# A change to a kernel

A Trainium2 kernel in raw Bass. Each change is traced through the code before it is run; then its result is given, and at the end why.

## The inputs

From the reference program:

~~~python
kernel_name = 'mk_adj_preln_d1_adj_r2_53883b'
_drawn_inputs = setup_inputs
def setup_inputs(seed: int=0):
    np.random.seed(seed)
    _w = jnp.asarray
    def _rec_inputs():
        import jax
        import jax.numpy as jnp
        _gk = jax.random.key(seed)
        x = 8.953e-05 + 1 * jax.random.normal(jax.random.fold_in(_gk, 1), (5000, 64), jnp.float32)
        _w = (1.0 + jnp.arange(5000, dtype=jnp.float32)) ** (-0.5)
        _w = _w / _w.mean()
        _pij = jnp.clip(0.0032 * _w[:, None] * _w[None, :], 0.0, 1.0)
        _a = jax.random.uniform(jax.random.fold_in(_gk, 2), (5000, 5000)) < _pij
        _a = jnp.logical_or(_a, jnp.eye(5000, dtype=bool))
        _af = _a.astype(jnp.float32)
        _af = _af * jax.random.uniform(jax.random.fold_in(_gk, 3), (5000, 5000), jnp.float32, 0.05, 1)
        adj = _af
        return (x, adj)
    x, adj = _rec_inputs()
    def _L0_gnn_setup():
        import jax, jax.numpy as jnp
        import numpy as np
        N = 5000
        F = 64
        H = 64
        EPS = 1e-07
        key = jax.random.key(seed)
        k1, k2, k3, k4, k5 = jax.random.split(key, 5)
        x = jax.random.normal(k1, (N, F), dtype=jnp.float32)
        adj_matrix = jax.random.uniform(k2, (N, N), dtype=jnp.float32)
        num_neighbors = jax.random.uniform(k3, (N,), dtype=jnp.float32)
        fc_w = jax.random.normal(k4, (H, 2 * F), dtype=jnp.float32) / np.sqrt(2 * F)
        fc_b = jax.random.normal(k5, (H,), dtype=jnp.float32) * 0.01
        return {'x': x, 'adj_matrix': adj_matrix, 'num_neighbors': num_neighbors, 'fc_w': fc_w, 'fc_b': fc_b}
    _L0_gnn_all = _L0_gnn_setup()
    _L0_gnn_in = {k: v for k, v in _L0_gnn_all.items() if k in ('num_neighbors', 'fc_w', 'fc_b')}
    del _L0_gnn_all
    return {'x': x, 'adj': adj, 'L0_gnn_num_neighbors': _L0_gnn_in['num_neighbors'], 'L0_gnn_fc_w': _L0_gnn_in['fc_w'], 'L0_gnn_fc_b': _L0_gnn_in['fc_b']}
def setup_inputs(seed=0):
    import zlib
    import numpy as np
    out = dict(_drawn_inputs(seed))
    spreads = {}
    factors = {}
    for name, (base, spread) in spreads.items():
        noise = np.random.default_rng([zlib.crc32(name.encode()), seed]).standard_normal(out[name].shape)
        drawn = base * np.exp(spread * noise) if base else spread * noise
        out[name] = jnp.asarray(drawn.astype(out[name].dtype))
    for name, factor in factors.items():
        out[name] = (out[name] * factor).astype(out[name].dtype)
    return out
~~~

## The kernel

This version passes the check below. Lines that stand in the diff are not repeated here, as marked.

~~~python
from contextlib import ExitStack
import numpy as np
import concourse.bass as bass
from concourse import mybir
# ... lines 5 to 320 stand in the diff
                dve.wait_ge(ln_dve, LN_OPS * part + 2)
                nc.vector.tensor_tensor(h_sb[:, t0:t1, :], x_sb[:, t0:t1, :], bcast(mean[:, t0:t1]),
                                        ALU.subtract).then_inc(ln_dve, 1)
# ... lines 324 to 330 stand in the diff
            def normalize(part):
                t0, t1 = PARTS[part]
                dve.wait_ge(ln_act, 2 * part + 2)
                nc.vector.reciprocal(rstd[:, t0:t1], std[:, t0:t1]).then_inc(ln_dve, 1)
                dve.wait_ge(ln_dve, LN_OPS * part + 6)
                nc.vector.tensor_tensor(h_sb[:, t0:t1, :], h_sb[:, t0:t1, :], bcast(rstd[:, t0:t1]),
# ... lines 337 to 479 stand in the diff
    x = np.ascontiguousarray(x)
    n, f = x.shape
    whole = n // P * P
    order = np.concatenate([np.arange(whole).reshape(P, whole // P).T.ravel(), np.arange(whole, n)])
    adj_t = np.asarray(adj)[order][:, order].T
    arrays = {"x": x}
    for g, (first, tiles, _) in enumerate(GROUPS):
        part = adj_t[:, first * P:(first + tiles) * P]
        arrays[f"adj_group{g}"] = np.ascontiguousarray(np.pad(part, ((0, 0), (0, -part.shape[1] % ALIGN))))
    arrays["num_neighbors"] = np.ascontiguousarray(L0_gnn_num_neighbors)
    arrays["fc_t"] = np.ascontiguousarray(np.asarray(L0_gnn_fc_w).T)
    arrays["fc_b"] = np.ascontiguousarray(L0_gnn_fc_b)
    nc = _bacc.Bacc("TRN2", target_bir_lowering=False, num_devices=1)
    ap = {k: nc.dram_tensor(k, v.shape, mybir.dt.from_np(v.dtype), kind="ExternalInput").ap() for k, v in arrays.items()}
    out = nc.dram_tensor("out", (n, f), F32, kind="ExternalOutput").ap()
    gnn_layer(nc, ap["x"], [ap[f"adj_group{g}"] for g in range(len(GROUPS))], ap["num_neighbors"], ap["fc_t"],
              ap["fc_b"], out)
    r = _run(nc, [arrays], core_ids=[0])
    return r.results[0]["out"]
~~~

## The check

Each version is built for the chip and then run in the instruction-level simulator with its race detector on. The run must end, and the outputs must be finite and agree with the reference within bounds. A version can fail by a data race, a semaphore race, a deadlock, NaN or inf, wrong values, a read of memory that it has not written, or a refusal by the build. The simulator fills memory that was never written with NaN and refuses most reads of bytes that still belong to an earlier tile. The race detector takes semaphore waits and drains, with what follows from them, as order. Queue order serves between TensorE's matmuls and transposes, except in the row-tile case below; on another engine it does not order a compute instruction's write after an earlier compute instruction's read, whatever the distance. It also counts as data races, when nothing orders them, two engines on one PSUM bank and 32-partition quadrant, reads included; two matmuls from different row tiles of one tiling mode into one bank and quadrant; and two Pool instructions in which different Q7 cores both read or both write the same 16 partitions, the cores being counted from each operand's start partition. A wait on an engine's compute instruction covers its earlier compute instructions. Most reads of SBUF or PSUM bytes last written under another tensor's name are refused, padding included.

## Change 1, to the kernel above

~~~diff
--- before.py
+++ after.py
@@ -5,316 +5,219 @@
 ALU = mybir.AluOpType
 ACT = mybir.ActivationFunctionType
 F32 = mybir.dt.float32
-F32R = mybir.dt.float32r
 AX_X = mybir.AxisListType.X
-P = 128
-BANK = 512
-BANK_TILES = BANK // P
-RAW = 7
-PLAIN = 4
-SPLITS = RAW - 1
-EXTRA = 3
-HALVES = 3
-PEEL = (10, 24, 10)
-LAST = 1
-ROUND = 8
+LANES = 128
+BLOCK = 512
+RUN = BLOCK // LANES
+HALF = 64
+SLOTS = 4
 LN_EPS = 1e-5
 DIV_EPS = 1e-7
-GROUPS = [(0, 16, 0), (16, 16, 4), (32, 8, 2)]
-ALIGN = 64
+P = 1
+GROUPS = [(0, 2048, 0), (2048, 2048, 2), (4096, 904, 4)]
+ALIGN = 1
 def gnn_layer(nc, x, adj_groups, num_neighbors, fc_t, fc_b, out):
     N, F = x.shape
-    CH = N // P
-    REM = N - CH * P
+    assert F == HALF
+    CH = N // LANES
+    REM = N - CH * LANES
     TILES = CH + 1
-    assert 0 < REM <= 32 and TILES % ROUND == 0 and all((CH - k - LAST) % RAW == 0 for k in PEEL) and 2 * F == P
+    FULL = CH // RUN
+    TAIL_RUN = CH - FULL * RUN
+    TAIL0 = FULL * BLOCK
+    REM0 = CH * LANES
+    assert 0 < REM <= 32 and TAIL_RUN == RUN - 1 and TILES % (2 * RUN) == 0
     G = len(GROUPS)
-    assert sum(g[1] for g in GROUPS) == TILES
-    WIDE = GROUPS[0][1] * P
-    ROUNDS = TILES // ROUND
-    REM_AT = 7
-    SUMS_AT = HALVES - 1
-    TRANSPOSE_AT = {1 + 3 * r: r for r in range(ROUNDS)}
-    HT_AT = {c + HALVES: r for c, r in TRANSPOSE_AT.items()}
-    SELF_AT = {c + 2: r for c, r in TRANSPOSE_AT.items()}
-    SELF_OUT_AT = {c + HALVES: r for c, r in SELF_AT.items()}
-    NEIGHBOR_AT = [{}, {5: 0, 14: 1}, {2: 2, 5: 3}]
-    FINISH_AT = [{c + HALVES: r for c, r in k.items()} for k in NEIGHBOR_AT]
-    def cols(g):
-        t0, tiles, _ = GROUPS[g]
-        return t0 * P, min(N, (t0 + tiles) * P) - t0 * P
+    BANKS = TILES // (2 * RUN)
+    LAST_W = N - (2 * BANKS - 1) * BLOCK
+    WIDE = max(g[1] for g in GROUPS)
     def banks(g):
-        w = cols(g)[1]
-        return [(GROUPS[g][2] + b, b * BANK, min(BANK, w - b * BANK)) for b in range(-(-w // BANK))]
-    def plain(n, s):
-        return s == PLAIN or (isinstance(n, int) and n < EXTRA)
-    def split_index(q, s):
-        return q * SPLITS + s - (s > PLAIN) - EXTRA
-    def half_slot(s):
-        return (s - (s > PLAIN)) % HALVES
-    def half_slot_free(n, s):
-        last = [s - d for d in range(1, RAW + 1) if (s - d) % RAW != PLAIN and half_slot((s - d) % RAW) == half_slot(s)][0]
-        return n + (last - s) + 1
+        first, w, b0 = GROUPS[g]
+        return range(b0, b0 + -(-w // (2 * BLOCK)))
+    def sides(g, b):
+        first, w, _ = GROUPS[g]
+        c = b * 2 * BLOCK - first
+        return [(0, c, min(BLOCK, w - c)), (1, c + BLOCK, min(BLOCK, w - c - BLOCK))]
+    LOADS = []
+    for g in range(G):
+        for m in range(FULL + 1):
+            n = RUN if m < FULL else TAIL_RUN
+            step = RUN if g < G - 1 else (2 if m < FULL else 1)
+            LOADS += [(g, m, i, min(n, i + step)) for i in range(0, n, step)]
+    FIRST_LOAD = [[ld[0] for ld in LOADS].index(g) for g in range(G)]
+    REM_AFTER = [4, FIRST_LOAD[1] + 1, FIRST_LOAD[2] + 1]
+    PREPARE_AFTER = {FIRST_LOAD[0] + 3 + b: b for b in range(BANKS)}
+    SELF_AFTER = {FIRST_LOAD[1] + 2 * b: b for b in range(2)}
+    SELF_AFTER |= {FIRST_LOAD[2] + 2 + 4 * b: b + 2 for b in range(3)}
+    NEIGHBOR_AFTER = {FIRST_LOAD[1] + 1 + 2 * b: b for b in range(2)}
+    NEIGHBOR_AFTER |= {FIRST_LOAD[2] + 4 + 4 * b: b + 2 for b in range(2)}
+    PARTS = [(0, 2 * RUN), (2 * RUN, TILES)]
+    LN_OPS = 8
     with ExitStack() as ctx:
         def sb(name, shape, dt=F32):
             return ctx.enter_context(nc.sbuf_tensor(name, shape, dt))
         def sem(name):
             return ctx.enter_context(nc.semaphore(name))
-        raw = [sb(f"raw{s}", [P, WIDE]) for s in range(RAW)]
-        hi = [sb(f"hi{s}", [P, WIDE], F32R) for s in range(HALVES)]
-        lo = [sb(f"lo{s}", [P, WIDE], F32R) for s in range(HALVES)]
+        raw = [sb(f"raw{s}", [LANES, RUN * WIDE]) for s in range(SLOTS)]
         adj_rem = sb("adj_rem", [REM, WIDE])
-        x_sb = sb("x_sb", [P, TILES, F])
-        h_sb = sb("h_sb", [P, TILES, F])
-        square = sb("square", [P, TILES, F])
-        self_sb = sb("self_sb", [P, TILES, F])
-        h_parts = sb("h_parts", [P, TILES, 2, F], F32R)
-        w_split = [sb(f"w_split{s}", [P, 2 * F], F32R) for s in range(RAW)]
-        w_plain = {s: sb(f"w_plain{s}", [P, 2 * F]) for s in (*range(EXTRA), PLAIN)}
-        w_rem = sb("w_rem", [REM, 2 * F])
-        ht = [sb(f"ht{i}", [F + 1, ROUND * P]) for i in range(2)]
-        sums = sb("sums", [P, WIDE])
-        prod = sb("prod", [P, ROUND * F])
-        w_self = sb("w_self", [F + 1, F])
+        x_sb = sb("x_sb", [LANES, TILES, F])
+        h_sb = sb("h_sb", [LANES, TILES, F])
+        out_sb = sb("out_sb", [LANES, TILES, F])
+        ht = sb("ht", [LANES, BANKS, BLOCK])
+        rnn_bc = sb("rnn_bc", [LANES, BANKS, BLOCK])
+        sums = [sb(f"sums{i}", [LANES, BLOCK]) for i in range(2)]
+        nn = sb("nn", [2 * BANKS, BLOCK])
+        rnn = sb("rnn", [2 * BANKS, BLOCK])
+        pick = sb("pick", [2 * BANKS, 2 * BANKS, HALF])
+        w_self = sb("w_self", [2 * F, F])
         w_nbr = sb("w_nbr", [2 * F, F])
-        nn = sb("nn", [P, TILES])
-        rnn = sb("rnn", [P, TILES])
-        ident = sb("ident", [P, P])
-        mean = sb("mean", [P, TILES])
-        var = sb("var", [P, TILES])
-        std = sb("std", [P, TILES])
-        rstd = sb("rstd", [P, TILES])
-        psum = [ctx.enter_context(nc.psum_tensor(f"bank{b}", [P, BANK], F32)) for b in range(8)]
-        T_BANKS, S_BANK = (2, 3), 0
-        PIECES = [(0, 8, 1), (8, 16, 1), (16, 24, 0), (24, 32, 1), (32, 36, 0), (36, 40, 1)]
-        END = 4
-        assert (G * CH - 1) % RAW == PLAIN
+        bias = sb("bias", [1, F])
+        bias_run = sb("bias_run", [1, RUN, F])
+        ones = sb("ones", [1, LANES])
+        ident = sb("ident", [LANES, LANES])
+        mean = sb("mean", [LANES, TILES])
+        var = sb("var", [LANES, TILES])
+        std = sb("std", [LANES, TILES])
+        rstd = sb("rstd", [LANES, TILES])
+        warm = sb("warm", [LANES, 1])
+        acc = [ctx.enter_context(nc.psum_tensor(f"acc{b}", [LANES, BLOCK], F32)) for b in range(BANKS)]
+        turned = ctx.enter_context(nc.psum_tensor("turned", [LANES, BLOCK], F32))
+        y = [ctx.enter_context(nc.psum_tensor(f"y{s}", [LANES, 2, RUN, F], F32)) for s in range(2)]
         x_cleared = sem("x_cleared")
         x_loaded = [sem("x_loaded_first"), sem("x_loaded_rest")]
         nn_cleared = sem("nn_cleared")
         nn_loaded = sem("nn_loaded")
         weights_loaded = sem("weights_loaded")
-        raw_loaded = [sem(f"raw_loaded{s}") for s in range(RAW)]
+        loaded = [sem(f"loaded{s}") for s in range(SLOTS)]
         rem_loaded = sem("rem_loaded")
         ln_dve = sem("ln_dve")
         ln_act = sem("ln_act")
         ident_cleared = sem("ident_cleared")
         ident_ready = sem("ident_ready")
-        ones_ready = sem("ones_ready")
-        h_hi_done = sem("h_hi_done")
-        h_lo_done = sem("h_lo_done")
-        plain_cleared = sem("plain_cleared")
-        rem_ready = sem("rem_ready")
-        staged = sem("staged")
-        hi_done = sem("hi_done")
-        lo_done = sem("lo_done")
-        pe_done = sem("pe_done")
-        rem_done = sem("rem_done")
-        ht_transposed = sem("ht_transposed")
-        ht_copied = sem("ht_copied")
-        self_summed = sem("self_summed")
-        self_copied = sem("self_copied")
-        sums_copied = sem("sums_copied")
-        y_ready = sem("y_ready")
-        combine = sem("combine")
-        bank_done = sem("bank_done")
-        last_sums_copied = sem("last_sums_copied")
-        rem_stored = sem("rem_stored")
+        warm_ready = sem("warm_ready")
+        pad_cleared = sem("pad_cleared")
+        small_ready = sem("small_ready")
+        rnn_chain = sem("rnn_chain")
+        load_used = sem("load_used")
+        rem_used = sem("rem_used")
+        turned_done = sem("turned_done")
+        turned_copied = sem("turned_copied")
+        spread_done = sem("spread_done")
+        spread_copied = sem("spread_copied")
+        scaled = sem("scaled")
+        y_done = sem("y_done")
         out_ready = sem("out_ready")
         stored = sem("stored")
-        rnn_chain = sem("rnn_chain")
-        table_loaded = sem("table_loaded")
-        LN_OPS = 8
-        PARTS = [(0, ROUND), (ROUND, TILES)]
-        x_main = x[0:CH * P, :].rearrange("(p t) f -> p t f", t=CH)
-        nn_main = num_neighbors[0:CH * P].rearrange("(p t) -> p t", t=CH)
-        nn_rem = num_neighbors[CH * P:N].rearrange("(p t) -> p t", t=1)
-        out_main = out[0:CH * P, :].rearrange("(p t) f -> p t f", t=CH)
-        bias_row = fc_b.rearrange("(a f) -> a f", a=1)
+        rem_stored = sem("rem_stored")
+        def runs(v, r):
+            return v.rearrange("(p i) f -> p (i f)", i=r)
         def bcast(v):
-            return v.unsqueeze(2).to_broadcast([P, v.shape[1], F])
-        def steps(eng, g, step, between=None):
-            def written_out(c):
-                n = g * CH + c
-                step(c, n, n // RAW, n % RAW)
-            for c in range(PEEL[g]):
-                written_out(c)
-                if between is not None:
-                    between(c)
-            with eng.Fori(0, (CH - PEEL[g] - LAST) // RAW) as it:
-                for j in range(RAW):
-                    c0 = PEEL[g] + j
-                    n0 = g * CH + c0
-                    step(it * RAW + c0, it * RAW + n0, it + n0 // RAW, n0 % RAW)
-            for c in range(CH - LAST, CH):
-                written_out(c)
-        def started(n, back):
-            return not isinstance(n, int) or n >= back
+            return v.unsqueeze(2).to_broadcast([LANES, v.shape[1], F])
         block = ctx.enter_context(nc.Block())
         @block.sync
         def _(sp):
-            def load(g):
-                w = cols(g)[1]
-                def step(c, n, q, s):
-                    if started(n, RAW):
-                        if not plain(n - RAW, s):
-                            sp.wait_ge(lo_done, split_index(q - 1, s) + 1)
-                        else:
-                            sp.wait_ge(pe_done, n - RAW + 1)
-                    k0 = c * P
-                    sp.dma_start(raw[s][:, 0:w], adj_groups[g][bass.ds(k0, P), 0:w]).then_inc(raw_loaded[s], 16)
-                return step
+            def load(n):
+                g, m, i0, i1 = LOADS[n]
+                w = GROUPS[g][1]
+                if n >= SLOTS:
+                    sp.wait_ge(load_used, n - SLOTS + 1)
+                r = RUN if m < FULL else TAIL_RUN
+                rows = runs(adj_groups[g][m * BLOCK:m * BLOCK + r * LANES, 0:w], r)
+                sp.dma_start(raw[n % SLOTS][:, 0:(i1 - i0) * w], rows[:, i0 * w:i1 * w]).then_inc(loaded[n % SLOTS], 16)
             def load_rem(g):
-                w = cols(g)[1]
+                w = GROUPS[g][1]
                 if g:
-                    sp.wait_ge(rem_done, g)
-                sp.dma_start(adj_rem[:, 0:w], adj_groups[g][CH * P:N, 0:w]).then_inc(rem_loaded, 16)
-            def store(t0, t1):
-                n_rows = min(t1, CH) - t0
-                sp.dma_start(out_main[:, t0:t0 + n_rows, :], self_sb[:, t0:t0 + n_rows, :]).then_inc(stored, 16)
-            sp.dma_start(x_sb[:, 0:ROUND, :], x_main[:, 0:ROUND, :]).then_inc(x_loaded[0], 16)
-            sp.dma_start(x_sb[:, ROUND:CH, :], x_main[:, ROUND:CH, :]).then_inc(x_loaded[1], 16)
+                    sp.wait_ge(rem_used, g)
+                sp.dma_start(adj_rem[:, 0:w], adj_groups[g][REM0:N, 0:w]).then_inc(rem_loaded, 16)
+            for m in range(2):
+                sp.dma_start(x_sb[:, RUN * m:RUN * (m + 1), :].rearrange("p t f -> p (t f)"),
+                             runs(x[m * BLOCK:(m + 1) * BLOCK, :], RUN)).then_inc(x_loaded[0], 16)
+            load(0)
+            sp.dma_start(x_sb[:, RUN * 2:RUN * FULL, :].rearrange("p (m i) f -> p m (i f)", i=RUN),
+                         x[2 * BLOCK:TAIL0, :].rearrange("(m p i) f -> p m (i f)", p=LANES, i=RUN)
+                         ).then_inc(x_loaded[1], 16)
+            sp.dma_start(x_sb[:, RUN * FULL:CH, :].rearrange("p t f -> p (t f)"),
+                         runs(x[TAIL0:REM0, :], TAIL_RUN)).then_inc(x_loaded[1], 16)
             sp.wait_ge(x_cleared, 1)
-            sp.dma_start(x_sb[0:REM, CH, :], x[CH * P:N, :]).then_inc(x_loaded[1], 16)
-            def between(g):
-                def other(c):
-                    if c == REM_AT - 2:
-                        load_rem(g)
-                    if g == 0 and c == RAW - 1:
-                        load_small()
-                return other
-            def load_small():
-                sp.wait_ge(table_loaded, 1)
-                sp.dma_start(nn[:, 0:CH], nn_main).then_inc(nn_loaded, 16)
-                sp.dma_start(nn[0:REM, CH:TILES], nn_rem).then_inc(nn_loaded, 16)
-                sp.dma_start(w_self[0:F, :], fc_t[0:F, :]).then_inc(weights_loaded, 16)
-                sp.dma_start(w_self[F:F + 1, :], bias_row).then_inc(weights_loaded, 16)
-                sp.dma_start(w_nbr[0:F, :], fc_t[F:2 * F, :]).then_inc(weights_loaded, 16)
-                sp.dma_start(w_nbr[F:2 * F, :], fc_t[F:2 * F, :]).then_inc(weights_loaded, 16)
-            for g in range(G):
-                steps(sp, g, load(g), between(g))
-                if g:
-                    t0, tiles, _ = GROUPS[g - 1]
-                    sp.wait_ge(out_ready, 2 * g)
-                    store(t0, t0 + tiles)
-            for k in range(END, len(PIECES)):
-                sp.wait_ge(out_ready, k + 1)
-                store(PIECES[k][0], PIECES[k][1])
-            sp.wait_ge(stored, 16 * (G - 1 + len(PIECES) - END))
+            sp.dma_start(x_sb[0:REM, CH, :], x[REM0:N, :]).then_inc(x_loaded[1], 16)
+            load(1)
+            sp.wait_ge(nn_cleared, 1)
+            sp.dma_start(nn[0:2 * BANKS - 1, :],
+                         num_neighbors[0:N - LAST_W].rearrange("(m n) -> m n", n=BLOCK)).then_inc(nn_loaded, 16)
+            sp.dma_start(nn[2 * BANKS - 1:2 * BANKS, 0:LAST_W],
+                         num_neighbors[N - LAST_W:N].rearrange("(m n) -> m n", m=1)).then_inc(nn_loaded, 16)
+            for s in range(2):
+                sp.dma_start(w_self[s * F:(s + 1) * F, :], fc_t[0:F, :]).then_inc(weights_loaded, 16)
+                sp.dma_start(w_nbr[s * F:(s + 1) * F, :], fc_t[F:2 * F, :]).then_inc(weights_loaded, 16)
+            sp.dma_start(bias[:], fc_b.rearrange("(a f) -> a f", a=1)).then_inc(weights_loaded, 16)
+            load_rem(0)
+            for n in range(2, len(LOADS)):
+                load(n)
+                if n in (FIRST_LOAD[1] - 2, FIRST_LOAD[2] - 2):
+                    load_rem(LOADS[n][0] + 1)
+            sp.wait_ge(out_ready, BANKS)
+            sp.dma_start(out[REM0:N, :], out_sb[0:REM, CH, :]).then_inc(rem_stored, 16)
+            sp.wait_ge(rem_stored, 16)
         @block.gpsimd
         def _(pool):
             nc.gpsimd.memset(ident[:], 0.0).then_inc(ident_cleared, 1)
             pool.wait_ge(ident_cleared, 1)
             nc.gpsimd.affine_select(out=ident[:], in_=ident[:], compare_op=ALU.not_equal, fill=1.0, base=0,
-                                    pattern=[[-1, P]], channel_multiplier=1).then_inc(ident_ready, 1)
-            pool.wait_ge(plain_cleared, len(w_plain) + 1)
-            pool.wait_ge(h_hi_done, 1)
-            pool.wait_ge(h_lo_done, 1)
-            def step(c, n, q, s):
-                if started(n, RAW):
-                    pool.wait_ge(pe_done, n - RAW + 1)
-                if not plain(n, s):
-                    nc.gpsimd.tensor_copy(w_split[s][:].rearrange("p (a b f) -> p a b f", a=1, b=2),
-                                          h_parts[:, bass.ds(c, 1), :, :]).then_inc(staged, 1)
-                else:
-                    nc.gpsimd.tensor_copy(w_plain[s][:, 0:F].rearrange("p (a f) -> p a f", a=1),
-                                          h_sb[:, bass.ds(c, 1), :]).then_inc(staged, 1)
-            def rest_of_h(c):
-                if c == ROUND - 1:
-                    pool.wait_ge(h_hi_done, 2)
-                    pool.wait_ge(h_lo_done, 2)
-                    nc.gpsimd.tensor_copy(w_rem[:, 0:F], h_sb[0:REM, CH, :]).then_inc(rem_ready, 1)
-            for g in range(G):
-                steps(pool, g, step, rest_of_h if g == 0 else None)
+                                    pattern=[[-1, LANES]], channel_multiplier=1).then_inc(ident_ready, 1)
         @block.scalar
         def _(act):
-            act.wait_ge(nn_cleared, 1)
-            nc.scalar.activation(std[:, 0:1], nn[:, 0:1], ACT.Sqrt).then_inc(table_loaded, 1)
-            def high(g):
-                w = cols(g)[1]
-                def step(c, n, q, s):
-                    if plain(n, s):
-                        return
-                    act.wait_ge(raw_loaded[s], 16 * q + 16)
-                    free = half_slot_free(n, s)
-                    if not isinstance(free, int) or free > 0:
-                        act.wait_ge(pe_done, free)
-                    nc.scalar.activation(hi[half_slot(s)][:, 0:w], raw[s][:, 0:w], ACT.Copy).then_inc(hi_done, 1)
-                return step
+            act.wait_ge(warm_ready, 1)
+            nc.scalar.activation(std[:, 0:1], warm[:], ACT.Sqrt)
             def ln_square(part):
                 t0, t1 = PARTS[part]
                 act.wait_ge(ln_dve, LN_OPS * part + 3)
-                nc.scalar.activation(square[:, t0:t1, :], h_sb[:, t0:t1, :], ACT.Square).then_inc(ln_act, 1)
+                nc.scalar.activation(out_sb[:, t0:t1, :], h_sb[:, t0:t1, :], ACT.Square).then_inc(ln_act, 1)
             def ln_std(part):
                 t0, t1 = PARTS[part]
                 act.wait_ge(ln_dve, LN_OPS * part + 5)
                 nc.scalar.activation(std[:, t0:t1], var[:, t0:t1], ACT.Sqrt).then_inc(ln_act, 1)
-            def split_h(part):
-                t0, t1 = PARTS[part]
-                act.wait_ge(ln_dve, LN_OPS * (part + 1))
-                nc.scalar.activation(h_parts[:, t0:t1, 0, :], h_sb[:, t0:t1, :], ACT.Copy).then_inc(h_hi_done, 1)
-            def copy_ht(r):
-                for i, b in enumerate(T_BANKS):
-                    act.wait_ge(ht_transposed, 2 * r + i + 1)
-                    if r >= 2 and i == 0:
-                        act.wait_ge(self_summed, r - 1)
-                    nc.scalar.activation(ht[r % 2][0:F, i * BANK:(i + 1) * BANK], psum[b][0:F, :],
-                                         ACT.Copy).then_inc(ht_copied, 1)
-            def copy_sums(g):
-                if g:
-                    act.wait_ge(y_ready, 2 * g)
+            def copy_turned(b):
+                act.wait_ge(turned_done, b + 1)
+                nc.scalar.activation(ht[:, b, :], turned[:], ACT.Copy).then_inc(turned_copied, 1)
+            def copy_spread(b):
+                act.wait_ge(spread_done, b + 1)
+                nc.scalar.activation(rnn_bc[:, b, :], y[b % 2][:].rearrange("p h i f -> p (h i f)"),
+                                     ACT.Copy).then_inc(spread_copied, 1)
+            def store(g):
+                t0 = banks(g)[0] * 2 * RUN
+                act.wait_ge(out_ready, banks(g)[-1] + 1)
                 if g < G - 1:
-                    act.wait_ge(pe_done, CH * (g + 1))
+                    t1 = (banks(g)[-1] + 1) * 2 * RUN
+                    act.dma_start(out[t0 * LANES:t1 * LANES, :].rearrange("(m p i) f -> p m (i f)", p=LANES, i=RUN),
+                                  out_sb[:, t0:t1, :].rearrange("p (m i) f -> p m (i f)", i=RUN)).then_inc(stored, 16)
                 else:
-                    act.wait_ge(bank_done, 1)
-                for b, c0, w in banks(g)[:1 if g == G - 1 else None]:
-                    nc.scalar.activation(sums[:, c0:c0 + w], psum[b][:, 0:w], ACT.Copy).then_inc(sums_copied, 1)
-            ln_square(0)
-            ln_std(0)
-            split_h(0)
-            ln_square(1)
+                    t1 = RUN * FULL
+                    act.dma_start(runs(out[t0 * LANES:t1 * LANES, :], RUN),
+                                  out_sb[:, t0:t1, :].rearrange("p t f -> p (t f)")).then_inc(stored, 16)
+                    act.dma_start(runs(out[TAIL0:REM0, :], TAIL_RUN),
+                                  out_sb[:, t1:CH, :].rearrange("p t f -> p (t f)")).then_inc(stored, 16)
+            for part in range(2):
+                ln_square(part)
+                ln_std(part)
+            for b in range(BANKS):
+                copy_turned(b)
+                copy_spread(b)
             for g in range(G):
-                def between(c, g=g):
-                    if g == 0 and c in (3, 5):
-                        (ln_std, split_h)[c // 5](1)
-                    if g and c == SUMS_AT:
-                        copy_sums(g - 1)
-                    if g == 1 and c in HT_AT:
-                        copy_ht(HT_AT[c])
-                steps(act, g, high(g), between)
-            copy_sums(G - 1)
-            act.wait_ge(out_ready, len(PIECES))
-            act.dma_start(out[CH * P:N, :], self_sb[0:REM, CH, :]).then_inc(rem_stored, 16)
-            act.wait_ge(rem_stored, 16)
+                store(g)
+            act.wait_ge(stored, 16 * (G + 1))
         @block.vector
         def _(dve):
+            nc.vector.memset(warm[:], 1.0).then_inc(warm_ready, 1)
             nc.vector.memset(x_sb[:, CH, :], 0.0).then_inc(x_cleared, 1)
             nc.vector.memset(nn[:], 1.0).then_inc(nn_cleared, 1)
-            for i in range(2):
-                nc.vector.memset(ht[i][F:F + 1, :], 1.0).then_inc(ones_ready, 1)
-            for w in (*w_plain.values(), w_rem):
-                nc.vector.memset(w[:], 0.0).then_inc(plain_cleared, 1)
-            def low(g):
-                w = cols(g)[1]
-                def step(c, n, q, s):
-                    if plain(n, s):
-                        return
-                    dve.wait_ge(hi_done, split_index(q, s) + 1)
-                    i = half_slot(s)
-                    nc.vector.tensor_tensor(lo[i][:, 0:w], raw[s][:, 0:w], hi[i][:, 0:w].bitcast(F32),
-                                            ALU.subtract).then_inc(lo_done, 1)
-                return step
-            def invert_neighbors():
-                dve.wait_ge(nn_loaded, 32)
-                nc.vector.tensor_scalar(nn[:], nn[:], DIV_EPS, None, ALU.add).then_inc(rnn_chain, 1)
-                dve.wait_ge(rnn_chain, 1)
-                nc.vector.reciprocal(rnn[:], nn[:]).then_inc(rnn_chain, 1)
+            nc.vector.memset(ones[:], 1.0).then_inc(small_ready, 1)
+            nc.vector.memset(acc[BANKS - 1][HALF:LANES, LAST_W:BLOCK], 0.0).then_inc(pad_cleared, 1)
             def center(part):
                 t0, t1 = PARTS[part]
                 if part:
-                    dve.wait_ge(x_loaded[1], 32)
+                    dve.wait_ge(x_loaded[1], 48)
                 else:
-                    dve.wait_ge(x_loaded[0], 16)
+                    dve.wait_ge(x_loaded[0], 32)
                 nc.vector.tensor_reduce(mean[:, t0:t1], x_sb[:, t0:t1, :], AX_X, ALU.add).then_inc(ln_dve, 1)
                 dve.wait_ge(ln_dve, LN_OPS * part + 1)
                 nc.vector.tensor_scalar(mean[:, t0:t1], mean[:, t0:t1], 1.0 / F, None, ALU.mult).then_inc(ln_dve, 1)
@@ -324,7 +227,7 @@
             def variance(part):
                 t0, t1 = PARTS[part]
                 dve.wait_ge(ln_act, 2 * part + 1)
-                nc.vector.tensor_reduce(var[:, t0:t1], square[:, t0:t1, :], AX_X, ALU.add).then_inc(ln_dve, 1)
+                nc.vector.tensor_reduce(var[:, t0:t1], out_sb[:, t0:t1, :], AX_X, ALU.add).then_inc(ln_dve, 1)
                 dve.wait_ge(ln_dve, LN_OPS * part + 4)
                 nc.vector.tensor_scalar(var[:, t0:t1], var[:, t0:t1], 1.0 / F, LN_EPS, ALU.mult,
                                         ALU.add).then_inc(ln_dve, 1)
@@ -337,143 +240,132 @@
                                         ALU.mult).then_inc(ln_dve, 1)
                 dve.wait_ge(ln_dve, LN_OPS * part + 7)
                 nc.vector.tensor_scalar(h_sb[:, t0:t1, :], h_sb[:, t0:t1, :], 0.0, None, ALU.max).then_inc(ln_dve, 1)
-            def low_h(part):
-                t0, t1 = PARTS[part]
-                dve.wait_ge(h_hi_done, part + 1)
-                nc.vector.tensor_tensor(h_parts[:, t0:t1, 1, :], h_sb[:, t0:t1, :],
-                                        h_parts[:, t0:t1, 0, :].bitcast(F32), ALU.subtract).then_inc(h_lo_done, 1)
-            def copy_self(r):
-                dve.wait_ge(self_summed, r + 1)
-                nc.vector.tensor_copy(self_sb[:, r * ROUND:(r + 1) * ROUND, :],
-                                      psum[S_BANK][:].rearrange("p (t f) -> p t f", f=F)).then_inc(self_copied, 1)
-            def finish(k):
-                t0, t1, b = PIECES[k]
-                t = slice(t0, t1)
-                p3 = prod[:, 0:(t1 - t0) * F].rearrange("p (t f) -> p t f", f=F)
-                dve.wait_ge(y_ready, k + 1)
-                if k == 0:
-                    dve.wait_ge(rnn_chain, 2)
-                nc.vector.tensor_tensor(p3, psum[b][:, 0:(t1 - t0) * F].rearrange("p (t f) -> p t f", f=F),
-                                        bcast(rnn[:, t]), ALU.mult).then_inc(combine, 1)
-                dve.wait_ge(combine, 2 * k + 1)
-                dve.wait_ge(self_copied, -(-t1 // ROUND))
-                nc.vector.tensor_tensor(self_sb[:, t, :], p3, self_sb[:, t, :], ALU.add).then_inc(combine, 1)
-                dve.wait_ge(combine, 2 * k + 2)
-                nc.vector.scalar_tensor_tensor(self_sb[:, t, :], self_sb[:, t, :], 0.0, x_sb[:, t, :],
-                                               ALU.max, ALU.add).then_inc(out_ready, 1)
-            def copy_last_sums():
-                b, c0, w = banks(G - 1)[1]
-                dve.wait_ge(y_ready, END)
-                dve.wait_ge(bank_done, 2)
-                nc.vector.tensor_copy(sums[:, c0:c0 + w], psum[b][:, 0:w]).then_inc(last_sums_copied, 1)
-            center(0)
-            variance(0)
-            normalize(0)
-            low_h(0)
-            center(1)
-            variance(1)
+            def invert_neighbors():
+                dve.wait_ge(nn_loaded, 32)
+                nc.vector.tensor_scalar(nn[:], nn[:], DIV_EPS, None, ALU.add).then_inc(rnn_chain, 1)
+                dve.wait_ge(rnn_chain, 1)
+                nc.vector.reciprocal(rnn[:], nn[:]).then_inc(rnn_chain, 1)
+            def spread_weights():
+                dve.wait_ge(ident_ready, 1)
+                k = 2 * BANKS
+                nc.vector.tensor_copy(pick[:], ident[0:k, 0:k].unsqueeze(2).to_broadcast([k, k, HALF])
+                                      ).then_inc(small_ready, 1)
+                dve.wait_ge(weights_loaded, 80)
+                nc.vector.tensor_copy(bias_run[:], bias[:].unsqueeze(1).to_broadcast([1, RUN, F])
+                                      ).then_inc(small_ready, 1)
+            def scale(g, b):
+                dve.wait_ge(load_used, (FIRST_LOAD + [len(LOADS)])[g + 1])
+                dve.wait_ge(spread_copied, b + 1)
+                if b >= 2:
+                    dve.wait_ge(y_done, b - 1)
+                nc.vector.tensor_tensor(sums[b % 2][:], acc[b][:], rnn_bc[:, b, :], ALU.mult).then_inc(scaled, 1)
+            def finish(b):
+                dve.wait_ge(y_done, b + 1)
+                for s in range(2):
+                    t0 = 2 * RUN * b + RUN * s
+                    last = nc.vector.scalar_tensor_tensor(out_sb[:, t0:t0 + RUN, :], y[s][:, b % 2, :, :], 0.0,
+                                                          x_sb[:, t0:t0 + RUN, :], ALU.max, ALU.add)
+                last.then_inc(out_ready, 1)
+            for part in range(2):
+                center(part)
+                variance(part)
+                normalize(part)
+            invert_neighbors()
+            spread_weights()
             for g in range(G):
-                def between(c, g=g):
-                    if g == 0 and c in (3, 5):
-                        (normalize, low_h)[c // 5](1)
-                    if g == 0 and c == PEEL[g] - 1:
-                        invert_neighbors()
-                    if g == 1 and c in SELF_OUT_AT:
-                        copy_self(SELF_OUT_AT[c])
-                    if c in FINISH_AT[g]:
-                        finish(FINISH_AT[g][c])
-                steps(dve, g, low(g), between)
-            copy_last_sums()
-            for k in range(END, len(PIECES)):
-                finish(k)
+                for b in banks(g):
+                    scale(g, b)
+                for b in banks(g):
+                    finish(b)
         @block.tensor
         def _(pe):
-            def transpose_h(r):
-                if r:
-                    pe.wait_ge(ht_copied, 2 * r)
+            def multiply(n):
+                g, m, i0, i1 = LOADS[n]
+                w = GROUPS[g][1]
+                pe.wait_ge(loaded[n % SLOTS], 16 * (n // SLOTS) + 16)
+                for i in range(i0, i1):
+                    t = m * RUN + i
+                    c = (i - i0) * w
+                    for b in banks(g):
+                        for s, c0, width in sides(g, b):
+                            last = nc.tensor.matmul(acc[b][s * HALF:(s + 1) * HALF, 0:width], h_sb[:, t, :],
+                                                    raw[n % SLOTS][:, c + c0:c + c0 + width],
+                                                    start=t == 0, stop=t == CH - 1,
+                                                    tile_position=(0, s * HALF))
+                last.then_inc(load_used, 1)
+            def remainder(g):
+                pe.wait_ge(rem_loaded, 16 * (g + 1))
+                for b in banks(g):
+                    for s, c0, width in sides(g, b):
+                        last = nc.tensor.matmul(acc[b][s * HALF:(s + 1) * HALF, 0:width], h_sb[0:REM, CH, :],
+                                                adj_rem[:, c0:c0 + width], start=False, stop=False,
+                                                tile_position=(0, s * HALF))
+                last.then_inc(rem_used, 1)
+            def turn(b):
+                if b:
+                    pe.wait_ge(turned_copied, b)
+                for i in range(RUN):
+                    t = 2 * RUN * b + i
+                    last = nc.tensor.transpose(turned[:, i * LANES:(i + 1) * LANES],
+                                               h_sb[:, t:t + RUN + 1:RUN, :], ident[:])
+                last.then_inc(turned_done, 1)
+            def spread(b):
+                if b >= 2:
+                    pe.wait_ge(spread_copied, b - 1)
+                for s in range(2):
+                    m = 2 * b + s
+                    last = nc.tensor.matmul(y[b % 2][s * HALF:(s + 1) * HALF].rearrange("p h i f -> p (h i f)"),
+                                            pick[:, m, :], rnn[:], start=True, stop=True,
+                                            tile_position=(0, s * HALF))
+                last.then_inc(spread_done, 1)
+            def self_part(b):
+                if b >= 2:
+                    pe.wait_ge(out_ready, b - 1)
                 else:
-                    pe.wait_ge(sums_copied, len(banks(0)))
-                for i in range(ROUND):
-                    t = r * ROUND + i
-                    b = T_BANKS[i // BANK_TILES]
-                    last = nc.tensor.transpose(psum[b][0:F, (i % BANK_TILES) * P:(i % BANK_TILES + 1) * P],
-                                               h_sb[:, t, :], ident[:])
-                    if i % BANK_TILES == BANK_TILES - 1:
-                        last.then_inc(ht_transposed, 1)
-            def self_part(r):
-                pe.wait_ge(ht_copied, 2 * (r + 1))
-                if r:
-                    pe.wait_ge(self_copied, r)
-                for i in range(ROUND):
-                    last = nc.tensor.matmul(psum[S_BANK][:, i * F:(i + 1) * F],
-                                            ht[r % 2][:, i * P:(i + 1) * P], w_self[:], start=True, stop=True)
-                last.then_inc(self_summed, 1)
-            def neighbor_part(k):
-                t0, t1, b = PIECES[k]
-                g = [t0 >= first for first, _, _ in GROUPS].count(True) - 1
-                i0 = t0 - GROUPS[g][0]
-                if k == len(PIECES) - 1:
-                    pe.wait_ge(last_sums_copied, 1)
-                else:
-                    before = sum(len(banks(j)) for j in range(g))
-                    pe.wait_ge(sums_copied, before + (i0 + t1 - t0) // BANK_TILES)
-                users = [j for j in range(k) if PIECES[j][2] == b]
-                if users:
-                    pe.wait_ge(combine, 2 * users[-1] + 1)
-                for i in range(t1 - t0):
-                    last = nc.tensor.matmul(psum[b][:, i * F:(i + 1) * F],
-                                            sums[:, (i0 + i) * P:(i0 + i + 1) * P], w_nbr[:], start=True, stop=True)
-                last.then_inc(y_ready, 1)
-            def remainder(g):
-                pe.wait_ge(rem_ready, 1)
-                pe.wait_ge(rem_loaded, 16 * (g + 1))
-                for b, c0, w in banks(g):
-                    last = nc.tensor.matmul(psum[b][:, 0:w], w_rem[:], adj_rem[:, c0:c0 + w], start=False, stop=False)
-                last.then_inc(rem_done, 1)
-            def multiply(g):
-                def step(c, n, q, s):
-                    first = isinstance(c, int) and c == 0
-                    end = isinstance(c, int) and c == CH - 1
-                    pe.wait_ge(staged, n + 1)
-                    if not plain(n, s):
-                        i = half_slot(s)
-                        pe.wait_ge(hi_done, split_index(q, s) + 1)
-                        for b, c0, w in banks(g):
-                            nc.tensor.matmul(psum[b][:, 0:w], w_split[s][:], hi[i][:, c0:c0 + w],
-                                             start=first, stop=False)
-                        pe.wait_ge(lo_done, split_index(q, s) + 1)
-                        for b, c0, w in banks(g):
-                            last = nc.tensor.matmul(psum[b][:, 0:w], w_split[s][:], lo[i][:, c0:c0 + w],
-                                                    start=False, stop=end)
-                    else:
-                        pe.wait_ge(raw_loaded[s], 16 * q + 16)
-                        for b, c0, w in banks(g):
-                            last = nc.tensor.matmul(psum[b][:, 0:w], w_plain[s][:], raw[s][:, c0:c0 + w],
-                                                    start=first, stop=end)
-                            if end and g == G - 1:
-                                last.then_inc(bank_done, 1)
-                    if not (end and g == G - 1):
-                        last.then_inc(pe_done, 1)
-                return step
-            for g in range(G):
-                if g == 2:
-                    pe.wait_ge(ht_copied, 2 * (TILES // ROUND))
-                def between(c, g=g):
-                    if c == REM_AT:
-                        remainder(g)
-                    if g == 1 and c in SELF_AT:
-                        self_part(SELF_AT[c])
-                    if g == 1 and c in TRANSPOSE_AT:
-                        transpose_h(TRANSPOSE_AT[c])
-                    if c in NEIGHBOR_AT[g]:
-                        neighbor_part(NEIGHBOR_AT[g][c])
-                steps(pe, g, multiply(g), between)
-                if g == 0:
-                    pe.wait_ge(ident_ready, 1)
-                    pe.wait_ge(ones_ready, 2)
-                    pe.wait_ge(weights_loaded, 64)
-            for k in range(END, len(PIECES)):
-                neighbor_part(k)
+                    pe.wait_ge(spread_copied, BANKS)
+                for s in range(2):
+                    nc.tensor.matmul(y[s][:, b % 2, :, :], ones[:], bias_run[:], start=True, stop=False)
+                for i in range(RUN):
+                    for s in range(2):
+                        k = slice(s * HALF, (s + 1) * HALF)
+                        nc.tensor.matmul(y[s][:, b % 2, i, :], ht[k, b, i * LANES:(i + 1) * LANES], w_self[k, :],
+                                         start=False, stop=False)
+            def lanes(m, i):
+                if m < FULL:
+                    return slice(i, BLOCK, RUN)
+                return slice(i, TAIL_RUN * LANES, TAIL_RUN) if i < TAIL_RUN else slice(TAIL_RUN * LANES, BLOCK)
+            def neighbor_part(b):
+                pe.wait_ge(scaled, b + 1)
+                for i in range(RUN):
+                    for s in range(2):
+                        k = slice(s * HALF, (s + 1) * HALF)
+                        last = nc.tensor.matmul(y[s][:, b % 2, i, :], sums[b % 2][k, lanes(2 * b + s, i)], w_nbr[k, :],
+                                                start=False, stop=i == RUN - 1)
+                last.then_inc(y_done, 1)
+            pe.wait_ge(pad_cleared, 1)
+            pe.wait_ge(ident_ready, 1)
+            pe.wait_ge(ln_dve, LN_OPS)
+            for n in range(len(LOADS)):
+                if n == 2:
+                    pe.wait_ge(ln_dve, 2 * LN_OPS)
+                multiply(n)
+                if n in REM_AFTER:
+                    remainder(REM_AFTER.index(n))
+                if n in PREPARE_AFTER:
+                    b = PREPARE_AFTER[n]
+                    if b == 0:
+                        pe.wait_ge(rnn_chain, 2)
+                        pe.wait_ge(small_ready, 3)
+                        pe.wait_ge(weights_loaded, 80)
+                    turn(b)
+                    spread(b)
+                if n in SELF_AFTER:
+                    b = SELF_AFTER[n]
+                    pe.wait_ge(turned_copied, b + 1)
+                    self_part(b)
+                if n in NEIGHBOR_AFTER:
+                    neighbor_part(NEIGHBOR_AFTER[n])
+            neighbor_part(BANKS - 1)
 def kernel(x, adj, L0_gnn_num_neighbors, L0_gnn_fc_w, L0_gnn_fc_b):
     import concourse.bacc as _bacc
     from concourse.bass_utils import run_bass_kernel_spmd as _run
~~~

### Trace

1. Hunks in order.
- Constants: `P = 1`, `LANES = 128`, `BLOCK = 512`, `RUN = 4`, `SLOTS = 4`, three column groups in units of one column.
- Setup: `LOADS` and the `*_AFTER` tables. SBUF holds four raw slots, `ht`, `rnn_bc`, `sums`, `pick`. PSUM holds `acc0..4`, `turned` and `y0..1`.
- SP: row-run loads, small loads, remainder loads. Pool: only `ident`. ACT: LN, PSUM copies, stores.
- DVE: `warm`, pad memset, LN with `out_sb` as scratch, reciprocal, `scale`, `finish`.
- PE: `multiply`, `remainder`, `turn`, `spread`, `self_part`, `neighbor_part`.

2. Numbers. N=5000 gives CH=39, REM=8, TILES=40, FULL=9, TAIL_RUN=3, REM0=4992, BANKS=5, LAST_W=392. Groups 0 and 1 have 10 loads each. Group 2 has 9·2+3=21. That makes 41 loads and `FIRST_LOAD=[0,10,20]`. `REM_AFTER=[4,11,21]`, and `turn`/`spread` come after loads 3..7. `SELF_AFTER={10:0,12:1,22:2,26:3,30:4}`, `NEIGHBOR_AFTER={11:0,13:1,24:2,28:3}`. With P=1 the host order is the identity and no columns are padded.

3. Space. Raw is 4·32=128 KiB, `adj_rem` 8, x/h/out 30, `ht` and `rnn_bc` 20, `sums` 4, `nn`/`rnn` 4, and the small tensors about 6. The total is near 200 KiB against about 208. PSUM is 5+1+2=8 banks, since each `y` is 2·4·64=512 fp32. It fits exactly.

4. Can a raw slot be overwritten early? Load n waits `load_used >= n-3`, so load 4 waits for multiply 0, load 8 for multiply 4, and load 40 for multiply 36. The consumer waits `16*(n//4)+16`. A later increment of a slot's semaphore cannot come until its earlier wait has passed. `load_rem(1)` after load 8 waits for remainder 0, which follows multiply 4. `load_rem(2)` after load 18 waits for remainder 1, which follows multiply 11. No cycle appears here.

5. Layer norm counts. `center` gives 3 increments, `variance` 2 and `normalize` 3, so 8 equals `LN_OPS`. ACT waits +3 and +5, and DVE waits `ln_act` 1,2 then 3,4. The x thresholds are 32 (two DMAs) and 48 (three). Tile 39's memset reaches the third DMA through `x_cleared`. Could the warm-up write of `std[:, 0:1]` race with `ln_std`? It precedes `ln_square`, whose `ln_act` increment DVE waits on before the increments that `ln_std` awaits, so it is covered. The scratch use of `out_sb` ends at the `LN_OPS * part + 4` wait, long before `finish` writes there.

6. Are the `acc` groups sound? Tile 0 has `start=True`. Halves s=0 and s=1 lie in different quadrants, so neither clears the other's bits. Bank 4's columns 392..511 on partitions 64..127 are zeroed by DVE, and PE waits on `pad_cleared`. The Trainium skill's PSUM page says that a start clears bits and not data, so `scale(2,4)` reads zeros there. Remainders run at 4, 11 and 21, after their group's first load and before the `load_used` values 10, 20 and 41 that `scale` awaits. While DVE reads banks 0 and 1, PE writes 2 and 3.

7. `turn`: for b=4 the slices pair tiles 32..35 with 36..39, inside 40. The stationary operand is a [128,2,64] pattern with 128 elements in all. The printed lines give no ground for a refusal, although the builder's handling of that shape is unseen. `turned` alternates through `turned_done`/`turned_copied`. `spread(b)` uses bank `y[b%2]` and for b≥2 waits for the copy of b-2. `copy_spread` waits for its own `spread_done`. Both close.

8. `self_part` row tiles: K rows 0..63 write `y[0]` and rows 64..127 write `y[1]`, so two 64-row tiles never share a bank. `sums` reuse: `scale` with b≥2 waits `y_done >= b-1`. `lanes` gives 128 columns in every case, with 384:512 for the remainder.

9. Does the start in `self_part(1)` damage half 0 of `y`? It clears the bits of the whole bank, but `neighbor_part(0)` stands earlier on PE and its accumulation is complete. The data stay, so the sums themselves survive.

10. Who may read `y` at that moment? The halves are addressed as `y[s][:, b % 2, :, :]`, so pieces 0 and 1 share the same two banks and all four quadrants. `finish(0)` on DVE begins on `dve.wait_ge(y_done, 1)`, reached after multiply 11 and `neighbor_part(0)`. PE then runs multiply 12 and `self_part(1)`. That needs `turned_copied >= 2` and, because b<2, only `pe.wait_ge(spread_copied, BANKS)`. Both were met while preparing. Neither mentions `out_ready`.

11. Is there an indirect order? Multiply 12 waits for `loaded[0]`; load 12 waits `load_used >= 9`, which is PE's own count. `neighbor_part(1)` waits `scaled >= 2`, but DVE issues both `scale` calls before `finish(0)`, so that covers nothing of `finish(0)`. In the other direction `finish(0)` needs only `y_done` 1, given before `self_part(1)`. Thus DVE's reads of `y0`/`y1` and PE's bias matmuls into the same banks have no order either way. The byte ranges are disjoint (columns 0..255 and 256..511), but the PSUM page states that a collision goes by bank and quadrant and not by address.

12. Does this repeat? `self_part(2)` waits `out_ready >= 1`, meaning `finish(0)`, while `finish(1)` may still be reading half 1 of the same banks. `self_part(3)` and `self_part(4)` likewise wait for the piece two back, leaving the preceding `finish` unordered. The double buffer protects bytes, not banks.

13. Remaining places. `stored` gets four DMAs, 64=16·(G+1). `out_ready` reaches 5. Group 2 stores tiles 32..35, 36..38 and the 8 remainder rows. The waits for `out_ready` 1, 2, 3 at loads 22, 26, 30 are supplied by `finish` 0, 1, 2, whose `y_done` comes at loads 11, 13, 24, so no deadlock.

14. Weighing: values, counts and space hold. The fault is DVE reading and PE writing one `y` bank without order, first at `finish(0)` against `self_part(1)`. It lies in the waits themselves, so it does not depend on a rare schedule. The forecast is a data race by PSUM bank; the unseen builder handling of the strided transpose is a smaller risk.

Verdict before the run: it fails with a data race (chance of passing: 6 in 100).

### Result

The version was refused by the build.

~~~text
AssertionError: matmul: the stationary operand (lhsT) lowers to [[2560, 128], [256, 2], [1, 64]], which must be a [K, M] pattern with exactly one free dimension (got 3 dims including the partition dim); slice or rearrange lhsT so its free dims merge (the compiler back end: "RHS AP can only have one free dimension")
  line 387, in kernel: gnn_layer(nc, ap["x"], [ap[f"adj_group{g}"] for g in range(len(GROUPS))], ap["num_neighbors"], ap["fc_t"],
  line 280, in gnn_layer: @block.tensor
  line 360, in _: turn(b)
  line 309, in turn: last = nc.tensor.transpose(turned[:, i * LANES:(i + 1) * LANES],
~~~

## Trying a fix

The message says that the stationary operand keeps two free dimensions: 128 partitions of row 2560 = 40·64, two blocks 256 = 4·64 apart, 64 elements each. That is `h_sb[:, t:t + RUN + 1:RUN, :]` in `turn(b)`, new in this change, pairing tiles four apart. The blocks are not adjacent, so they cannot merge; step 7 counted only the elements. A repair needs one-tile operands and the same pairing in `turned`. Two identity products per `i`, one per half, supply it in the form `multiply` already uses; reordering `h_sb` would touch many more lines. No other printed stationary operand has two free dimensions. The refusal hid the fault of steps 10 to 12: `self_part(b)` must wait for `finish(b - 1)`, so that wait is mended too.

~~~diff
--- before.py
+++ after.py
@@ -306,7 +306,9 @@
                     pe.wait_ge(turned_copied, b)
                 for i in range(RUN):
-                    t = 2 * RUN * b + i
-                    last = nc.tensor.transpose(turned[:, i * LANES:(i + 1) * LANES],
-                                               h_sb[:, t:t + RUN + 1:RUN, :], ident[:])
+                    for s in range(2):
+                        t = 2 * RUN * b + RUN * s + i
+                        last = nc.tensor.matmul(turned[s * HALF:(s + 1) * HALF, i * LANES:(i + 1) * LANES],
+                                                h_sb[:, t, :], ident[:], start=True, stop=True,
+                                                tile_position=(0, s * HALF))
                 last.then_inc(turned_done, 1)
             def spread(b):
@@ -320,6 +322,6 @@
                 last.then_inc(spread_done, 1)
             def self_part(b):
-                if b >= 2:
-                    pe.wait_ge(out_ready, b - 1)
+                if b:
+                    pe.wait_ge(out_ready, b)
                 else:
                     pe.wait_ge(spread_copied, BANKS)
~~~

Each new product has a [128, 64] stationary operand and writes the half that `ht` expects; `last` still closes `turned_done`. The new waits for `out_ready` 1 to 4 at loads 12, 22, 26 and 30 follow the `y_done` increments at 11, 13, 24 and 28, and the `scale` calls before each `finish` need only earlier loads, so no cycle forms. The remaining risk is unbuilt code: the small-K matmuls and the 64-row tiles without `tile_position`. Chance of passing: 77 in 100.

The patched version passed the check.

The run confirms that the two identity products build and that the values agree; the patched version was not run on a chip. The patch cures the refusal. The changed wait in `self_part` had no run alone, so the race it answers is not proven by one. The patch gives up overlap of `finish(b - 1)` with `self_part(b)`, and the single transpose per pair. "counted only the elements" is false: step 7 also checked "inside 40". "A repair needs one-tile operands" is too narrow: two adjacent tiles would merge into one free dimension as well.

## Why change 1 failed

The deciding rule comes from the message: a stationary operand must be a [K, M] pattern with exactly one free dimension, a limit it attributes to the compiler back end. A slice that keeps several blocks of more than one element meets it only if the step between the blocks equals the element count of one block times the step inside it. Before change 1 the transpose took one tile, `h_sb[:, t, :]`, whose elements form a single run, so the rule was met.

The trace in hindsight. Step 7 missed the fault. It had the operand in hand, "a [128,2,64] pattern with 128 elements in all", and went on with only a note that the builder's handling of that shape was unseen. The element count and the tile bounds were checked, but whether the two free dimensions merge was not. The pattern could be worked out from the slice and the shape of `h_sb`; the rule against it is in the message, not in the printed lines. Step 14 named this only as the smaller risk, and its forecast of a data race as the outcome was false.

The race of steps 10 to 12 was never put to a run, because the failing version was not built and the patched version already carries the longer wait. The printed code does show that the order is missing: `self_part(1)` is held only by `turned_copied` and `spread_copied`, and later pieces wait for `out_ready, b - 1`. In the patched version `if b:` with `pe.wait_ge(out_ready, b)` makes every later `self_part` wait for the preceding `finish`.

To carry over. When a change hands a matmul or transpose a stationary operand sliced over two or more free dimensions, write out its [step, count] pairs and check that they merge into one free dimension; a correct total element count is not enough.
